# A change to a kernel

A Trainium2 kernel in Tile for eight cores. Each change is traced through the code before it is run; then its result is given, and at the end why.

## The inputs

From the reference program:

~~~python
kernel_name = 'mk_macaron_d1_jaxref_r4_767e16'
_drawn_inputs = setup_float32
def setup_float32(seed: int=0):
    np.random.seed(seed)
    _w = jnp.asarray
    def _L0_attn_setup():
        import jax, jax.numpy as jnp
        import numpy as np
        EMBED = 256
        HEADS = 16
        key = jax.random.key(0)
        ks = jax.random.split(key, 6)
        N, S = (1, 1024)
        half = EMBED // 2
        x = jax.random.normal(ks[0], (N, S, EMBED), dtype=jnp.float32)
        Wq = jax.random.normal(ks[1], (half, half), dtype=jnp.float32) * 0.02
        Wk = jax.random.normal(ks[2], (half, half), dtype=jnp.float32) * 0.02
        Wv = jax.random.normal(ks[3], (half, half), dtype=jnp.float32) * 0.02
        Wo = jax.random.normal(ks[4], (EMBED, half), dtype=jnp.float32) * 0.02
        bo = jnp.zeros((EMBED,), dtype=jnp.float32)
        return {'x': x, 'Wq': Wq, 'Wk': Wk, 'Wv': Wv, 'Wo': Wo, 'bo': bo}
    _L0_attn_in = _L0_attn_setup()
    def _L0_ffn_setup():
        import jax, jax.numpy as jnp
        import numpy as np
        B, N, D = (4, 512, 256)
        SPARSITY = 0.01
        key = jax.random.key(0)
        k1, k2, k3 = jax.random.split(key, 3)
        x = jax.random.normal(k1, (B, N, D), dtype=jnp.float32)
        spatial = jax.random.normal(k2, (D, D), dtype=jnp.float32) * 0.02
        freq = jnp.fft.fft(spatial, axis=-1)
        k = int(D * SPARSITY)
        mag = jnp.abs(freq)
        kth = jax.lax.top_k(mag, k)[0][:, -1:]
        w_sparse = jnp.where(mag >= kth, freq, 0.0 + 0j)
        bias = jax.random.normal(k3, (D,), dtype=jnp.float32) * 0.01
        return {'x': x, 'w_freq_real': jnp.real(w_sparse).astype(jnp.float32), 'w_freq_imag': jnp.imag(w_sparse).astype(jnp.float32), 'bias': bias}
    _L0_ffn_in = _L0_ffn_setup()
    _d = {'L0_attn_x': _L0_attn_in['x'], 'L0_attn_Wq': _L0_attn_in['Wq'], 'L0_attn_Wk': _L0_attn_in['Wk'], 'L0_attn_Wv': _L0_attn_in['Wv'], 'L0_attn_Wo': _L0_attn_in['Wo'], 'L0_attn_bo': _L0_attn_in['bo'], 'L0_ffn_w_freq_real': _L0_ffn_in['w_freq_real'], 'L0_ffn_w_freq_imag': _L0_ffn_in['w_freq_imag'], 'L0_ffn_bias': _L0_ffn_in['bias']}
    _x0 = _d['L0_attn_x']
    _d['L0_attn_x'] = jax.random.normal(jax.random.fold_in(jax.random.key(0), 1), (8, 512, 256), dtype=_x0.dtype)
    del _x0
    return _d
def setup_float32(seed=0):
    import zlib
    import numpy as np
    out = dict(_drawn_inputs(seed))
    spreads = {'L0_attn_bo': (0.0, 0.1)}
    factors = {'L0_attn_Wq': 8.0,
     'L0_attn_Wk': 8.0,
     'L0_attn_Wv': 8.0,
     'L0_attn_Wo': 8.0,
     'L0_ffn_bias': 6.884}
    for name, (base, spread) in spreads.items():
        noise = np.random.default_rng([zlib.crc32(name.encode()), seed]).standard_normal(out[name].shape)
        drawn = base * np.exp(spread * noise) if base else spread * noise
        out[name] = jnp.asarray(drawn.astype(out[name].dtype))
    for name, factor in factors.items():
        out[name] = (out[name] * factor).astype(out[name].dtype)
    return out
def setup_inputs():
    return {k: jnp.asarray(v).astype(jnp.bfloat16) for k, v in setup_float32(0).items()}
~~~

## The kernel

This version passes the check below. Lines that stand in the diff are not repeated here, as marked.

~~~python
import numpy as np
import ml_dtypes
import concourse.bass as bass
import concourse.tile as tile
from concourse import mybir
BF = mybir.dt.bfloat16
F32 = mybir.dt.float32
ALU = mybir.AluOpType
ACTF = mybir.ActivationFunctionType
# ... lines 10 to 285 stand in the diff
~~~

## The check

Each version is built for the chip and then run in the instruction-level simulator with its race detector on. The run must end, and the outputs must be finite and agree with the reference within bounds. A version can fail by a data race, a semaphore race, a deadlock, NaN or inf, wrong values, a read of memory that it has not written, or a refusal by the build. The simulator fills memory that was never written with NaN and refuses most reads of bytes that still belong to an earlier tile. Tile gives a tile its slot at its first write; tiles of one tag take their slots in the order in which the code first writes them, while other ready work may be reordered; a deadlock over slots is found when the kernel is built. The race detector takes semaphore waits and drains, with what follows from them, as order. Queue order serves between TensorE's matmuls and transposes, except in the row-tile case below; on another engine it does not order a compute instruction's write after an earlier compute instruction's read, whatever the distance. It also counts as data races, when nothing orders them, two engines on one PSUM bank and 32-partition quadrant, reads included; two matmuls from different row tiles of one tiling mode into one bank and quadrant; and two Pool instructions in which different Q7 cores both read or both write the same 16 partitions, the cores being counted from each operand's start partition. A wait on an engine's compute instruction covers its earlier compute instructions. Most reads of SBUF or PSUM bytes last written under another tensor's name are refused, padding included.

## Change 1, to the kernel above

~~~diff
--- before.py
+++ after.py
@@ -10,276 +10,381 @@
 PSUM = bass.MemoryType.PSUM
 S, D, HD = 512, 256, 128
 EPS = 1e-5
+BANK = 2048
 def input_shard_spec():
     return {"L0_attn_x": (("core_a", "core_b", "hbm"), None, None)}
 def _dft_table():
     n = np.arange(256)
     th = 2.0 * np.pi * ((n[:, None] * n[None, :]) % 256) / 256.0
     c, s = np.cos(th), np.sin(th)
-    return np.concatenate([s, c, -s], axis=1).astype(ml_dtypes.bfloat16)
+    c1 = c.copy()
+    c1[0, :] = 0.0
+    first = np.concatenate([c1[:128], s[:128]], axis=1)
+    second = np.concatenate([c[128:], s[128:]], axis=1)
+    return np.concatenate([first, second, c[:128]], axis=1).astype(ml_dtypes.bfloat16)
 def _small_table():
-    ident = np.eye(128)
     p = np.arange(128)
-    head_mask = ((p[:, None] % 32) // 8 == np.arange(4)[None, :]).astype(np.float64)
-    pad = np.zeros((128, 4))
-    return np.concatenate([ident, head_mask, pad], axis=1).astype(ml_dtypes.bfloat16)
+    diags = [np.diag(((p % 32) // 8 == j).astype(np.float64)) for j in range(4)]
+    rows = np.zeros((128, 128))
+    rows[0, :] = 0.5
+    rows[1, :] = 1.0
+    return np.concatenate([np.eye(128)] + diags + [rows], axis=1).astype(ml_dtypes.bfloat16)
 def kernel(tc, ins, outs):
     nc = tc.nc
     x_in, out = ins["L0_attn_x"], outs[0]
     dft = nc.inline_tensor(_dft_table(), "dft_table")
     small = nc.inline_tensor(_small_table(), "small_table")
-    blocks = [(0, 256), (256, 128), (384, 128)]
     groups = [list(range(8))]
+    ET = mybir.EngineType
     with (
         tc.sbuf_pool(name="const", bufs=1) as cp,
         tc.sbuf_pool(name="work", bufs=1) as wp,
-        tc.sbuf_pool(name="ptiles", bufs=8) as pp,
+        tc.sbuf_pool(name="ptiles", bufs=12) as pp,
+        tc.sbuf_pool(name="tail", bufs=2) as tp,
+        tc.tile_pool(name="psum", bufs=1, space=PSUM) as ps,
+        tc.manual_schedule(engines={ET.PE, ET.Activation, ET.DVE, ET.Pool}),
     ):
+        def bank(name, b, shape, dtype=F32):
+            return ps.tile(shape, dtype, name=name, offset=b * BANK)
         nc.scalar.preload_act_table_set("natural_log_exp_and_others")
-        xs = cp.tile([128, 4, D], BF, name="xs")
+        cs = cp.tile([128, 1280], BF, name="cs")
+        wr = cp.tile([128, 2, D], BF, name="wr")
+        wi = cp.tile([128, 2, D], BF, name="wi")
+        xs = [cp.tile([128, 2, D], BF, name=f"xs{h}") for h in range(2)]
+        sm = cp.tile([128, 768], BF, name="sm")
         xv = x_in[0].rearrange("(t p) d -> p t d", p=128)
-        nc.sync.dma_start(out=xs[:, 0:2, :], in_=xv[:, 0:2, :])
-        wri = cp.tile([128, 2, 2, D], BF, name="wri")
-        nc.scalar.dma_start(out=wri[:, :, 0, :], in_=ins["L0_ffn_w_freq_real"].rearrange("(t p) o -> p t o", p=128))
-        nc.scalar.dma_start(out=wri[:, :, 1, :], in_=ins["L0_ffn_w_freq_imag"].rearrange("(t p) o -> p t o", p=128))
-        cs = cp.tile([128, 2, 768], BF, name="cs")
-        dv = dft.rearrange("(t p) c -> p t c", p=128)
-        nc.sync.dma_start(out=cs[:, 0, :], in_=dv[:, 0, :])
-        nc.scalar.dma_start(out=cs[:, 1, :], in_=dv[:, 1, :])
-        nc.sync.dma_start(out=xs[:, 2:4, :], in_=xv[:, 2:4, :])
-        sm = cp.tile([128, 136], BF, name="sm")
-        nc.gpsimd.dma_start(out=sm[:], in_=small[:, :])
-        ident = sm[:, 0:128]
+        nc.sync.dma_start(out=cs[:, 0:512], in_=dft[:, 0:512])
+        nc.scalar.dma_start(out=wr[:], in_=ins["L0_ffn_w_freq_real"].rearrange("(t p) o -> p t o", p=128))
+        nc.sync.dma_start(out=wi[:], in_=ins["L0_ffn_w_freq_imag"].rearrange("(t p) o -> p t o", p=128))
+        nc.scalar.dma_start(out=cs[:, 512:1024], in_=dft[:, 512:1024])
+        nc.sync.dma_start(out=xs[0][:], in_=xv[:, 0:2, :])
+        nc.scalar.dma_start(out=xs[1][:], in_=xv[:, 2:4, :])
+        nc.sync.dma_start(out=sm[:], in_=small[:, :])
+        nc.scalar.dma_start(out=cs[:, 1024:1280], in_=dft[:, 1024:1280])
+        rows = cp.tile([2, D], BF, name="rows")
+        nc.gpsimd.dma_start(out=rows[0:1, :], in_=ins["L0_ffn_bias"][None, :])
+        nc.gpsimd.dma_start(out=rows[1:2, :], in_=ins["L0_attn_bo"][None, :])
         wqkv = cp.tile([128, 3, HD], BF, name="wqkv")
         for i, n in enumerate(["L0_attn_Wq", "L0_attn_Wk", "L0_attn_Wv"]):
             nc.gpsimd.dma_start(out=wqkv[:, i, :], in_=ins[n][:, :])
         wo = cp.tile([128, 2, HD], BF, name="wo")
         nc.sync.dma_start(out=wo[:], in_=ins["L0_attn_Wo"].rearrange("(t p) h -> p t h", p=128))
-        bias_b = cp.tile([128, 2, D], BF, name="bias_b")
-        nc.sync.dma_start(out=bias_b[:, 0, :], in_=ins["L0_ffn_bias"][None, :].to_broadcast((128, D)))
-        nc.sync.dma_start(out=bias_b[:, 1, :], in_=ins["L0_attn_bo"][None, :].to_broadcast((128, D)))
+        bias_b = cp.tile([128, D], BF, name="bias_b")
+        nc.sync.dma_start(out=bias_b[:], in_=ins["L0_ffn_bias"][None, :].to_broadcast((128, D)))
+        bo_b = cp.tile([128, D], BF, name="bo_b")
+        nc.sync.dma_start(out=bo_b[:], in_=ins["L0_attn_bo"][None, :].to_broadcast((128, D)))
+        ident = sm[:, 0:128]
+        diags = sm[:, 128:640]
+        consts = sm[0:2, 640:768]
+        warm = cp.tile([128, 512], BF, name="warm")
+        nc.vector.memset(warm[:], 0.0)
         eps_t = cp.tile([128, 1], F32, name="eps_t")
         nc.vector.memset(eps_t[:], EPS)
+        nhalf = cp.tile([128, 1], F32, name="nhalf")
+        nc.vector.memset(nhalf[:], -0.5)
         vm = cp.tile([128, 4, 4, HD], BF, name="vm")
-        nc.gpsimd.memset(vm[:], 0.0)
         om = cp.tile([128, 4, HD], BF, name="om")
-        nc.gpsimd.memset(om[:], 0.0)
+        nc.vector.memset(vm[:], 0.0)
+        nc.vector.memset(om[:], 0.0)
         for j in range(4):
-            nc.gpsimd.memset(om[:, j, :].rearrange("p (c e) -> p c e", e=32)[:, :, 8 * j : 8 * j + 8], 1.0)
-        hm = cp.tile([128, 4], F32, name="hm")
-        nc.vector.tensor_copy(out=hm[:], in_=sm[:, 128:132])
-        nc.vector.memset(wri[0:1, 0, :, :], 0.0)
+            nc.vector.memset(om[:, j, :].rearrange("p (c e) -> p c e", e=32)[:, :, 8 * j : 8 * j + 8], 1.0)
         hb = cp.tile([128, D], F32, name="hb")
-        nc.gpsimd.tensor_scalar(out=hb[:], in0=bias_b[:, 0, :], scalar1=0.5, scalar2=0.0, op0=ALU.mult, op1=ALU.add)
-        xhb = wp.tile([128, 4, D], F32, name="xhb")
-        z1 = wp.tile([128, 4, D], BF, name="z1")
-        z1t = wp.tile([128, 2, S], BF, name="z1t")
-        mm_w = wp.tile([128, 2, D], BF, name="mm_w")
+        z1 = [wp.tile([128, D], BF, name=f"z1_{t}") for t in range(4)]
+        z1t = [wp.tile([128, 2, 256], BF, name=f"z1t{h}") for h in range(2)]
+        mm_w = [wp.tile([128, D], BF, name=f"mm_w{i}") for i in range(2)]
         womat = wp.tile([128, 2 * D], BF, name="womat")
-        wqkvt = wp.tile([128, 3, HD], BF, name="wqkvt")
-        at = wp.tile([128, 2, 512], BF, name="at")
-        x1 = wp.tile([128, 4, D], F32, name="x1")
-        x1b = wp.tile([128, 4, D], F32, name="x1b")
-        x1c = wp.tile([128, 4, D], BF, name="x1c")
+        wqm = wp.tile([128, 512], BF, name="wqm")
+        wkvt = wp.tile([128, 2, HD], BF, name="wkvt")
+        win = wp.tile([128, 2, D], BF, name="win")
+        at = [wp.tile([128, 512], BF, name=f"at{i}") for i in range(2)]
+        x1c = [wp.tile([128, D], BF, name=f"x1c{t}") for t in range(4)]
         x1ct = wp.tile([128, 2, S], BF, name="x1ct")
-        z2 = wp.tile([128, 4, HD], BF, name="z2")
-        z2t = wp.tile([128, S], BF, name="z2t")
-        qt = wp.tile([128, S], BF, name="qt")
-        ktm = wp.tile([128, 4, S], BF, name="ktm")
-        st1 = wp.tile([128, 4, 6], F32, name="st1")
-        mv1 = wp.tile([128, 4, 2], F32, name="mv1")
-        rs1 = wp.tile([128, 4, 1], F32, name="rs1")
-        st2 = wp.tile([128, 4, 6], F32, name="st2")
-        mv2 = wp.tile([128, 4, 2], F32, name="mv2")
-        rs2 = wp.tile([128, 4, 1], F32, name="rs2")
-        def rstd(dst, mv):
-            nc.scalar.activation(dst, mv, ACTF.Ln, bias=eps_t[:])
-            nc.scalar.activation(dst, dst, ACTF.Exp, scale=-0.5)
-        with tc.tile_pool(name="ps_pro", bufs=1, space=PSUM) as ps:
-            for t in range(4):
-                nc.vector.bn_stats(out=st1[:, t, :], in_=xs[:, t, :])
-                nc.vector.bn_aggr(out=mv1[:, t, :], in_=st1[:, t, :])
-                rstd(rs1[:, t, :], mv1[:, t, 1:2])
-                nc.vector.tensor_scalar(
-                    out=z1[:, t, :], in0=xs[:, t, :], scalar1=mv1[:, t, 0:1], scalar2=rs1[:, t, :],
-                    op0=ALU.subtract, op1=ALU.mult,
-                )
-                nc.gpsimd.tensor_add(out=xhb[:, t, :], in0=xs[:, t, :], in1=hb[:])
+        z2 = [wp.tile([128, HD], BF, name=f"z2_{t}") for t in range(4)]
+        z2t = [wp.tile([128, n], BF, name=f"z2t_{i}") for i, n in enumerate((128, 128, 256))]
+        kt_s = [wp.tile([128, n], BF, name=f"kt_{i}") for i, n in enumerate((128, 128, 256))]
+        qm = [wp.tile([128, 4, 128], BF, name=f"qm{b}") for b in range(4)]
+        mv1 = [wp.tile([128, 2, 2], F32, name=f"mv1_{h}") for h in range(2)]
+        rs1 = [wp.tile([128, 2], F32, name=f"rs1_{h}") for h in range(2)]
+        mv2 = [wp.tile([128, 2], F32, name=f"mv2_{t}") for t in range(4)]
+        rs2 = [wp.tile([128, 1], F32, name=f"rs2_{t}") for t in range(4)]
+        def z2t_of(t):
+            return z2t[t][:] if t < 2 else z2t[2][:, (t - 2) * 128 : (t - 1) * 128]
+        def k_of(t):
+            return kt_s[t][:] if t < 2 else kt_s[2][:, (t - 2) * 128 : (t - 1) * 128]
+        def rstd(dst, var, on_act=True):
+            if on_act:
+                nc.scalar.activation(dst, var, ACTF.Ln, bias=eps_t[:])
+                nc.scalar.activation(dst, dst, ACTF.Exp, scale=-0.5)
+            else:
+                nc.gpsimd.tensor_scalar(out=dst, in0=var, scalar1=EPS, scalar2=1.0, op0=ALU.add, op1=ALU.mult)
+                nc.gpsimd.tensor_tensor(out=dst, in0=dst, in1=nhalf[:], op=ALU.pow)
+        def stats(dst, src, name):
+            st = wp.tile([128, 6], F32, name=name)
+            nc.vector.bn_stats(out=st[:], in_=src)
+            return lambda: nc.vector.bn_aggr(out=dst, in_=st[:])
+        def xhat(t):
+            h, n = divmod(t, 2)
+            nc.vector.tensor_scalar(
+                out=z1[t][:], in0=xs[h][:, n, :], scalar1=mv1[h][:, n, 0:1], scalar2=rs1[h][:, n : n + 1],
+                op0=ALU.subtract, op1=ALU.mult,
+            )
+        def mm(out_, lhsT, rhs, start, stop, **kw):
+            nc.tensor.matmul(out_, lhsT=lhsT, rhs=rhs, start=start, stop=stop, skip_group_check=True, **kw)
+        wps = bank("wps", 0, [128, 512])
+        for _ in range(5):
+            mm(wps[:], warm[:, 0:128], warm[:], True, True)
+        nc.vector.tensor_scalar(out=win[:], in0=wi[:], scalar1=-1.0, scalar2=None, op0=ALU.mult)
+        pa = [bank(f"pa{i}", i, [128, 512]) for i in range(2)]
+        for kt in range(2):
+            c0 = 512 * kt
             for ot in range(2):
-                pa = ps.tile([128, 512], F32, name="pa", tag="pa", bufs=2)
+                mm(pa[ot][:], wr[:, kt, ot * 128 : ot * 128 + 128], cs[:, c0 : c0 + 512], kt == 0, False)
+            for ot in range(2):
                 osl = slice(ot * 128, ot * 128 + 128)
-                for n, (kt, ri) in enumerate([(0, 0), (0, 1), (1, 0), (1, 1)]):
-                    rhs = cs[:, kt, 256:768] if ri == 0 else cs[:, kt, 0:512]
-                    nc.tensor.matmul(pa[:], lhsT=wri[:, kt, ri, osl], rhs=rhs, start=n == 0, stop=n == 3)
-                nc.scalar.copy(out=at[:, ot, 0:256], in_=pa[:, 0:256])
-                nc.vector.tensor_copy(out=at[:, ot, 256:512], in_=pa[:, 256:512])
-            pm = ps.tile([128, 2, D], F32, name="pm")
+                mm(pa[ot][:, 0:256], wi[:, kt, osl], cs[:, c0 + 256 : c0 + 512], False, kt == 1)
+                mm(pa[ot][:, 256:512], win[:, kt, osl], cs[:, c0 : c0 + 256], False, kt == 1)
+        ag = [stats(mv1[0][:, n, :], xs[0][:, n, :], f"st1_{n}") for n in range(2)]
+        ag[0]()
+        ag[1]()
+        rstd(rs1[0][:], mv1[0][:, :, 1])
+        ag2 = stats(mv1[1][:, 0, :], xs[1][:, 0, :], "st1_2")
+        xhat(0)
+        xhat(1)
+        ag3 = stats(mv1[1][:, 1, :], xs[1][:, 1, :], "st1_3")
+        ag2()
+        ag3()
+        rstd(rs1[1][:], mv1[1][:, :, 1])
+        nc.scalar.copy(out=at[0][:], in_=pa[0][:])
+        nc.scalar.copy(out=at[1][:], in_=pa[1][:])
+        def z1_transpose(h):
+            pt = bank(f"pt{h}", 3, [128, 4, 128], BF)
+            for n in range(2):
+                for dt in range(2):
+                    nc.tensor.transpose(pt[:, 2 * dt + n, :], z1[2 * h + n][:, dt * 128 : dt * 128 + 128], ident)
+            nc.scalar.copy(out=z1t[h][:], in_=pt[:].rearrange("p (d n) f -> p d (n f)", d=2))
+        z1_transpose(0)
+        pm = [bank(f"pm{i}", 4 + i, [128, D]) for i in range(2)]
+        for n, (ot, ri) in enumerate([(0, 1), (0, 0), (1, 1), (1, 0)]):
             for jt in range(2):
-                for n, (ot, ri) in enumerate([(0, 0), (0, 1), (1, 0), (1, 1)]):
-                    lo = ri * 256 + jt * 128
-                    rhs = cs[:, ot, 512:768] if ri == 1 else cs[:, ot, 256:512]
-                    nc.tensor.matmul(
-                        pm[:, jt, :], lhsT=at[:, ot, lo : lo + 128], rhs=rhs,
-                        start=n == 0 and jt == 0, stop=n == 3, skip_group_check=True,
-                    )
-            nc.scalar.mul(out=mm_w[:, 0, :], in_=pm[:, 0, :], mul=0.5 / 256)
+                lo = ri * 256 + jt * 128
+                if ri == 1:
+                    rhs = cs[:, 512 * ot + 256 : 512 * ot + 512]
+                else:
+                    rhs = cs[:, 1024:1280] if ot == 0 else cs[:, 512:768]
+                mm(pm[jt][:], at[ot][:, lo : lo + 128], rhs, n == 0, n == 3)
+        xhat(2)
+        nc.scalar.mul(out=mm_w[0][:], in_=pm[0][:], mul=0.5 / 256)
+        nc.vector.tensor_scalar(out=mm_w[1][:], in0=pm[1][:], scalar1=0.5 / 256, scalar2=None, op0=ALU.mult)
+        xhat(3)
+        x1t = [bank("x1_0", 6, [128, D]), bank("x1_1", 7, [128, D]), bank("x1_23", 4, [128, 2, D])]
+        x1 = [x1t[0][:], x1t[1][:], x1t[2][:, 0, :], x1t[2][:, 1, :]]
+        def x1_pre(t, dst, with_bo, start):
+            h, n = divmod(t, 2)
+            mm(dst, ident, xs[h][:, n, :], start, False)
+            r = 2 if with_bo else 1
+            mm(dst, consts[0:r, :], rows[0:r, :], False, False)
+        def x1_main(t, dst, stop):
+            h, n = divmod(t, 2)
+            for dt in range(2):
+                mm(dst, z1t[h][:, dt, n * 128 : n * 128 + 128], mm_w[dt][:], False, stop and dt == 1)
+        pwq = bank("pwq", 0, [128, 512])
+        mm(pwq[:], wqkv[:, 0, :], diags, True, True)
+        pw = bank("pw", 2, [128, 256], BF)
+        for i in range(2):
+            nc.tensor.transpose(pw[:, i * 128 : i * 128 + 128], wqkv[:, 1 + i, :], ident)
+        for t in range(2):
+            x1_pre(t, x1[t], False, True)
+        for t in range(2):
+            x1_main(t, x1[t], True)
+        nc.scalar.copy(out=wqm[:], in_=pwq[:])
+        z1_transpose(1)
+        for t in (2, 3):
+            x1_pre(t, x1[t], False, t == 2)
+        for t in (2, 3):
+            x1_main(t, x1[t], True)
+        def ln2(t):
+            a = stats(mv2[t][:], x1[t], f"st2_{t}")
+            a()
+            rstd(rs2[t][:], mv2[t][:, 1:2], t < 2)
+        def z2_of(t):
             nc.vector.tensor_scalar(
-                out=mm_w[:, 1, :], in0=pm[:, 1, :], scalar1=0.5 / 256, scalar2=None, op0=ALU.mult
+                out=z2[t][:], in0=x1[t][:, 0:HD], scalar1=mv2[t][:, 0:1], scalar2=rs2[t][:],
+                op0=ALU.subtract, op1=ALU.mult,
             )
-            for t in range(4):
-                pt = ps.tile([128, 2, 128], BF, name="pt", tag="pt", bufs=2)
-                for dt in range(2):
-                    nc.tensor.transpose(pt[:, dt, :], z1[:, t, dt * 128 : dt * 128 + 128], ident)
-                nc.vector.tensor_copy(out=z1t[:, :, t * 128 : t * 128 + 128], in_=pt[:])
-            pw = ps.tile([128, 5, 128], BF, name="pw")
-            for i in range(3):
-                nc.tensor.transpose(pw[:, i, :], wqkv[:, i, :], ident)
-            for i in range(2):
-                nc.tensor.transpose(pw[:, 3 + i, :], wo[:, i, :], ident)
-            nc.scalar.copy(out=wqkvt[:], in_=pw[:, 0:3, :])
-            nc.scalar.copy(out=womat[:, 0:256], in_=pw[:, 3:5, :].rearrange("p a b -> p (a b)"))
-            pz = ps.tile([128, 4, HD], BF, name="pz")
-            for t in range(4):
-                pf = ps.tile([128, D], F32, name="pf", tag="pa", bufs=2)
-                for dt in range(2):
-                    nc.tensor.matmul(
-                        pf[:], lhsT=z1t[:, dt, t * 128 : t * 128 + 128], rhs=mm_w[:, dt, :], start=dt == 0, stop=dt == 1
-                    )
-                nc.vector.tensor_add(out=x1[:, t, :], in0=pf[:], in1=xhb[:, t, :])
-                nc.vector.bn_stats(out=st2[:, t, :], in_=x1[:, t, :])
-                nc.vector.bn_aggr(out=mv2[:, t, :], in_=st2[:, t, :])
-                rstd(rs2[:, t, :], mv2[:, t, 1:2])
-                nc.vector.tensor_scalar(
-                    out=z2[:, t, :], in0=x1[:, t, 0:HD], scalar1=mv2[:, t, 0:1], scalar2=rs2[:, t, :],
-                    op0=ALU.subtract, op1=ALU.mult,
-                )
-                nc.tensor.transpose(pz[:, t, :], z2[:, t, :], ident)
-                nc.scalar.copy(out=z2t[:, t * 128 : t * 128 + 128], in_=pz[:, t, :])
-            pq = ps.tile([128, S], F32, name="pq", tag="pa", bufs=2)
-            nc.tensor.matmul(pq[:], lhsT=wqkvt[:, 0, :], rhs=z2t[:], start=True, stop=True)
-            nc.scalar.copy(out=qt[:], in_=pq[:])
-            pk = ps.tile([128, S], F32, name="pk", tag="pa", bufs=2)
-            nc.tensor.matmul(pk[:], lhsT=wqkvt[:, 1, :], rhs=z2t[:], start=True, stop=True)
+        ln2(0)
+        ln2(1)
+        z2_of(0)
+        z2_of(1)
+        nc.scalar.copy(out=wkvt[:], in_=pw[:, 0:256].rearrange("p (a b) -> p a b", a=2))
+        ln2(2)
+        def z2_transpose(b, tiles):
+            pz = bank(f"pz{tiles[0]}", b, [128, len(tiles), 128], BF)
+            for n, t in enumerate(tiles):
+                nc.tensor.transpose(pz[:, n, :], z2[t][:], ident)
+            return pz
+        pz = z2_transpose(0, [0])
+        nc.scalar.copy(out=z2t[0][:], in_=pz[:, 0, :])
+        pq = [bank(f"pq0_{i}", 1 + i, [128, 2, 128]) for i in range(2)]
+        pk = bank("pk0", 3, [128, 128])
+        for i in range(2):
+            for j in range(2):
+                jj = 2 * i + j
+                mm(pq[i][:, j, :], wqm[:, jj * 128 : jj * 128 + 128], z2t[0][:], j == 0, True)
+            if i == 0:
+                mm(pk[:], wkvt[:, 0, :], z2t[0][:], True, True)
+        nc.vector.tensor_copy(out=qm[0][:, 0:2, :], in_=pq[0][:])
+        nc.scalar.copy(out=kt_s[0][:], in_=pk[:])
+        nc.scalar.copy(out=qm[0][:, 2:4, :], in_=pq[1][:])
+        blocks = [(0, 128), (128, 128), (256, 128), (384, 128)]
+        units = [(b, kt, ip) for b in range(4) for kt in range(4) for ip in range(2)]
+        slots = [0, 1, 0, 1, 0, 1] + [(2, 0, 1)[i % 3] for i in range(26)]
+        pts = {}
+        def emit_e(u):
+            if u >= len(units):
+                return
+            b, kt, ip = units[u]
+            e = bank(f"e{u}", 2 * slots[u], [128, 2, 512])
+            for a in range(2):
+                rsl = slice(32 * (2 * ip + a), 32 * (2 * ip + a) + 32)
+                mm(e[:, a, :], k_of(kt)[rsl, :], qm[b][rsl, :, :].rearrange("p j q -> p (j q)"), True, True)
+            p = pp.tile([128, 2, 512], BF, name="p", tag="p")
+            nc.scalar.activation(p[:], e[:], ACTF.Exp, scale=0.25)
+            pts[u] = p
+        def emit_av(n, od):
+            b, kt, _ = units[2 * n]
+            p = (pts.pop(2 * n), pts.pop(2 * n + 1))
             for j in range(4):
-                nc.vector.tensor_scalar(
-                    out=ktm[:, j, :], in0=pk[:], scalar1=hm[:, j : j + 1], scalar2=None, op0=ALU.mult
-                )
-            pv = ps.tile([128, 4, HD], F32, name="pv", tag="pm")
-            for kt in range(4):
-                nc.tensor.matmul(
-                    pv[:, kt, :], lhsT=z2t[:, kt * 128 : kt * 128 + 128], rhs=wqkvt[:, 2, :],
-                    start=kt == 0, stop=True, skip_group_check=True,
-                )
+                for kind in range(2):
+                    for i in range(4):
+                        csl = slice(32 * i, 32 * i + 32)
+                        lhsT = vm[:, j, kt, csl] if kind == 0 else om[:, j, csl]
+                        mm(
+                            od[csl, kind, :], lhsT, p[i // 2][:, i % 2, j * 128 : j * 128 + 128],
+                            kt == 0 and j == 0 and kind == 0, True, tile_position=(0, 32 * i),
+                        )
+        emit_e(0)
+        emit_e(1)
+        pz = z2_transpose(5, [1])
+        nc.vector.tensor_copy(out=z2t[1][:], in_=pz[:, 0, :])
+        ln2(3)
+        pk = bank("pk1", 5, [128, 128])
+        mm(pk[:], wkvt[:, 0, :], z2t[1][:], True, True)
+        nc.vector.tensor_copy(out=kt_s[1][:], in_=pk[:])
+        z2_of(2)
+        z2_of(3)
+        pz = z2_transpose(5, [2, 3])
+        emit_e(2)
+        nc.vector.tensor_copy(out=z2t[2][:], in_=pz[:].rearrange("p a b -> p (a b)"))
+        def evac_v(t0, pv):
             for j in range(4):
                 nc.vector.tensor_copy(
-                    out=vm[:, j, :, :].rearrange("p t (c e) -> p (t c) e", e=32)[:, :, 8 * j : 8 * j + 8],
+                    out=vm[:, j, t0 : t0 + 2, :].rearrange("p t (c e) -> p (t c) e", e=32)[:, :, 8 * j : 8 * j + 8],
                     in_=pv[:].rearrange("p t (c e) -> p (t c) e", e=32)[:, :, 8 * j : 8 * j + 8],
                 )
-            pwm = ps.tile([128, D], F32, name="pwm", tag="pw")
+        def value(t0, b):
+            pv = bank(f"pv{t0}", b, [128, 2, HD])
+            for n in range(2):
+                mm(pv[:, n, :], z2t_of(t0 + n), wkvt[:, 1, :], n == 0, True)
+            return pv
+        def centred(t):
+            nc.vector.scalar_tensor_tensor(
+                out=x1c[t][:], in0=x1[t], scalar=mv2[t][:, 0:1], in1=bo_b[:], op0=ALU.subtract, op1=ALU.add
+            )
+        def queries(b, bk):
+            pq_ = bank(f"pq{b}", bk, [128, 4, 128])
+            for j in range(4):
+                mm(pq_[:, j, :], wqm[:, j * 128 : j * 128 + 128], z2t_of(b), j == 0, True)
+            nc.vector.tensor_copy(out=qm[b][:], in_=pq_[:])
+        pk = bank("pk23", 5, [128, 256])
+        mm(pk[:], wkvt[:, 0, :], z2t[2][:], True, True)
+        nc.vector.tensor_copy(out=kt_s[2][:], in_=pk[:])
+        emit_e(3)
+        pv = value(0, 5)
+        evac_v(0, pv)
+        centred(0)
+        centred(1)
+        emit_e(4)
+        pv = value(2, 5)
+        evac_v(2, pv)
+        centred(2)
+        centred(3)
+        def wo_m():
+            pwm = bank("pwm", 7, [128, 2 * D])
             for et in range(2):
-                nc.tensor.matmul(pwm[:], lhsT=wo[:, et, :], rhs=mm_w[:, et, :], start=et == 0, stop=et == 1)
-            nc.vector.tensor_copy(out=womat[:, 256:512], in_=pwm[:])
-        with (
-            tc.tile_pool(name="ps_e", bufs=3, space=PSUM) as pe,
-            tc.tile_pool(name="ps_o", bufs=1, space=PSUM) as po,
-            tc.tile_pool(name="ps_m", bufs=1, space=PSUM) as pmisc,
-            tc.sbuf_pool(name="tail", bufs=2) as tp,
-        ):
+                mm(pwm[:, et * 128 : et * 128 + 128], wo[:, et, :], ident, et == 0, True)
+            for et in range(2):
+                mm(pwm[:, D:], wo[:, et, :], mm_w[et][:], False, et == 1)
+            nc.vector.tensor_copy(out=womat[:], in_=pwm[:])
+        def x1c_transpose(dt):
+            pc = bank(f"pc{dt}", 7, [128, S], BF)
             for t in range(4):
-                nc.gpsimd.tensor_add(out=x1b[:, t, :], in0=x1[:, t, :], in1=bias_b[:, 1, :])
-                nc.vector.tensor_scalar(
-                    out=x1c[:, t, :], in0=x1b[:, t, :], scalar1=mv2[:, t, 0:1], scalar2=None, op0=ALU.subtract
-                )
+                nc.tensor.transpose(pc[:, t * 128 : t * 128 + 128], x1c[t][:, dt * 128 : dt * 128 + 128], ident)
+            nc.vector.tensor_copy(out=x1ct[:, dt, :], in_=pc[:])
+        def norm(b, od):
+            src_d, src_o = od[:, 1, :], od[:, 0, :]
+            if b < 3:
+                ods = tp.tile([128, 2, 128], F32, name="ods", tag="ods")
+                nc.vector.tensor_copy(out=ods[:], in_=od[:])
+                src_d, src_o = ods[:, 1, :], ods[:, 0, :]
+            rd = tp.tile([128, 128], F32, name="rd", tag="rd")
+            nc.vector.reciprocal(out=rd[:], in_=src_d)
+            att = tp.tile([128, 128], BF, name="att", tag="att")
+            nc.vector.tensor_mul(out=att[:], in0=src_o, in1=rd[:])
+            return att
+        pxs = {}
+        def finish_pre(t):
+            px = bank(f"px{t}", 7, [128, 2, D])
+            x1_pre(t, px[:, 0, :], True, True)
+            x1_main(t, px[:, 0, :], False)
             for dt in range(2):
-                pc = pmisc.tile([128, S], BF, name="pc", tag="misc")
-                for t in range(4):
-                    nc.tensor.transpose(pc[:, t * 128 : t * 128 + 128], x1c[:, t, dt * 128 : dt * 128 + 128], ident)
-                nc.vector.tensor_copy(out=x1ct[:, dt, :], in_=pc[:])
-            for b, (q0, qn) in enumerate(blocks):
-                nk = 512 // qn
-                od = po.tile([128, 2, 256], F32, name="od", tag="od")
-                units = []
-                for j in range(4):
-                    for kg in range(4 // nk):
-                        for ip in range(2):
-                            units.append((j, kg, ip))
-                nav = [0]
-                def emit_e(u):
-                    j, kg, ip = u
-                    e = pe.tile([128, 2, 512], F32, name="e", tag="e")
-                    for k2 in range(nk):
-                        kt = kg * nk + k2
-                        for a in range(2):
-                            i = 2 * ip + a
-                            nc.tensor.matmul(
-                                e[:, a, k2 * qn : k2 * qn + qn],
-                                lhsT=ktm[32 * i : 32 * i + 32, j, kt * 128 : kt * 128 + 128],
-                                rhs=qt[32 * i : 32 * i + 32, q0 : q0 + qn],
-                                start=k2 == 0, stop=True, skip_group_check=True,
-                            )
-                    p = pp.tile([128, 2, 512], BF, name="p", tag="p")
-                    nc.scalar.activation(p[:], e[:], ACTF.Exp, scale=0.25)
-                    return p
-                def emit_av(u, p):
-                    j, kg, ip = u
-                    for k2 in range(nk):
-                        kt = kg * nk + k2
-                        first = j == 0 and kg == 0 and k2 == 0
-                        for a in range(2):
-                            i = 2 * ip + a
-                            csl = slice(32 * i, 32 * i + 32)
-                            nc.tensor.matmul(
-                                od[csl, 0, 0:qn], lhsT=vm[:, j, kt, csl], rhs=p[:, a, k2 * qn : k2 * qn + qn],
-                                start=first, stop=True, skip_group_check=True, tile_position=(0, 32 * i),
-                            )
-                            nc.tensor.matmul(
-                                od[csl, 1, 0:qn], lhsT=om[:, j, csl], rhs=p[:, a, k2 * qn : k2 * qn + qn],
-                                start=False, stop=True, skip_group_check=True, tile_position=(0, 32 * i),
-                            )
-                prev = None
-                for u in units:
-                    p = emit_e(u)
-                    if prev is not None:
-                        emit_av(*prev)
-                    prev = (u, p)
-                emit_av(*prev)
-                rd = tp.tile([128, 256], F32, name="rd", tag="rd")
-                nc.vector.reciprocal(out=rd[:, 0:qn], in_=od[:, 1, 0:qn])
-                att = tp.tile([128, 256], BF, name="att", tag="att")
-                nc.vector.tensor_mul(out=att[:, 0:qn], in0=od[:, 0, 0:qn], in1=rd[:, 0:qn])
-                for tt in range(qn // 128):
-                    t = q0 // 128 + tt
-                    px = pmisc.tile([128, 2, D], F32, name="px", tag="misc")
-                    for dt in range(2):
-                        nc.tensor.matmul(
-                            px[:, 1, :], lhsT=x1ct[:, dt, t * 128 : t * 128 + 128], rhs=mm_w[:, dt, :],
-                            start=dt == 0, stop=False, skip_group_check=True,
-                        )
-                    nc.tensor.matmul(
-                        px[:].rearrange("p a b -> p (a b)"), lhsT=att[:, tt * 128 : tt * 128 + 128], rhs=womat[:],
-                        start=False, stop=True, skip_group_check=True,
-                    )
-                    x2 = tp.tile([128, D], F32, name="x2", tag="x2")
-                    nc.vector.tensor_add(out=x2[:], in0=px[:, 0, :], in1=x1b[:, t, :])
-                    st3 = tp.tile([128, 6], F32, name="st3", tag="st3")
-                    mv3 = tp.tile([128, 2], F32, name="mv3", tag="mv3")
-                    rs3 = tp.tile([128, 1], F32, name="rs3", tag="rs3")
-                    nc.vector.bn_stats(out=st3[:], in_=x2[:])
-                    nc.vector.bn_aggr(out=mv3[:], in_=st3[:])
-                    rstd(rs3[:], mv3[:, 1:2])
-                    x2h = tp.tile([128, D], F32, name="x2h", tag="x2h")
-                    nc.vector.tensor_add(out=x2h[:], in0=x2[:], in1=hb[:])
-                    ob = wp.tile([128, D], BF, name=f"ob{t}")
-                    nc.vector.scalar_tensor_tensor(
-                        out=ob[:], in0=px[:, 1, :], scalar=rs3[:], in1=x2h[:], op0=ALU.mult, op1=ALU.add
-                    )
-                    ev = wp.tile([128, 8, D], BF, name=f"ev{t}")
-                    with tc.collective(replica_groups=groups, shared_outs=[ev[:]], sems=1) as cc:
-                        (recv,) = cc.sems
-                        inc = cc.remote_dma_broadcast_einops(
-                            ev[:], ob[:], remote_sem=recv, repeat="R p f -> S p R f"
-                        )
-                        cc.wait_inc(recv, inc, acquire=[ev[:]])
-                    nc.sync.dma_start(
-                        out=out[:, t * 128 : t * 128 + 128, :].rearrange("r p d -> p r d"), in_=ev[:]
-                    )
+                mm(px[:, 1, :], x1ct[:, dt, t * 128 : t * 128 + 128], mm_w[dt][:], False, False)
+            pxs[t] = px
+        def finish(t, att):
+            px = pxs.pop(t)
+            mm(px[:].rearrange("p a b -> p (a b)"), att[:], womat[:], False, True)
+            st3 = tp.tile([128, 6], F32, name="st3", tag="st3")
+            mv3 = tp.tile([128, 2], F32, name="mv3", tag="mv3")
+            rs3 = tp.tile([128, 1], F32, name="rs3", tag="rs3")
+            x2h = tp.tile([128, D], F32, name="x2h", tag="x2h")
+            ob = wp.tile([128, D], BF, name=f"ob{t}")
+            nc.vector.bn_stats(out=st3[:], in_=px[:, 0, :])
+            nc.vector.bn_aggr(out=mv3[:], in_=st3[:])
+            rstd(rs3[:], mv3[:, 1:2], t == 3)
+            nc.vector.tensor_add(out=x2h[:], in0=px[:, 0, :], in1=hb[:])
+            nc.vector.scalar_tensor_tensor(
+                out=ob[:], in0=px[:, 1, :], scalar=rs3[:], in1=x2h[:], op0=ALU.mult, op1=ALU.add
+            )
+            ev = wp.tile([128, 8, D], BF, name=f"ev{t}")
+            with tc.collective(replica_groups=groups, shared_outs=[ev[:]], sems=1) as cc:
+                (recv,) = cc.sems
+                inc = cc.remote_dma_broadcast_einops(ev[:], ob[:], remote_sem=recv, repeat="R p f -> S p R f")
+                cc.wait_inc(recv, inc, acquire=[ev[:]])
+            nc.sync.dma_start(out=out[:, t * 128 : t * 128 + 128, :].rearrange("r p d -> p r d"), in_=ev[:])
+        od = None
+        att = None
+        for n in range(16):
+            b, kt, _ = units[2 * n]
+            emit_e(2 * n + 3) if n else None
+            emit_e(2 * n + 4) if n else None
+            if kt == 0:
+                od = bank(f"od{b}", 6, [128, 2, 128])
+            emit_av(n, od)
+            if n == 0:
+                queries(1, 7)
+                nc.gpsimd.tensor_scalar(out=hb[:], in0=bias_b[:], scalar1=0.5, scalar2=0.0, op0=ALU.mult, op1=ALU.add)
+            elif n == 1:
+                wo_m()
+            elif n == 2:
+                x1c_transpose(0)
+            elif n == 3:
+                x1c_transpose(1)
+            elif n in (4, 8):
+                queries(n // 4 + 1, 7)
+            if n in (5, 9, 12):
+                finish_pre((n - 1) // 4 - 1 if n < 12 else 2)
+            if n in (6, 10, 13):
+                finish(n // 4 - 1, att)
+            if kt == 3:
+                att = norm(b, od)
+        finish_pre(3)
+        finish(3, att)
~~~

### Trace

1. Hunks in order.
 - `_dft_table`: now [128,1280], holding c1|s, c|s and c of rows 0-127; row 0 of c1 is zero.
 - `_small_table`: ident, four diagonal masks, and constant rows 0.5 and 1.0 at columns 640:768.
 - Pools: one PSUM pool addressed by `offset=b * BANK`, manual order on PE, ACT, DVE and Pool, and `p` with 12 slots.
 - Loads: `cs`, `wr`, `wi`, `xs[h]`, `rows`, `bo_b`. Memsets move to DVE; `warm` and `nhalf` are new.
 - Prologue: `pa`, `pm`, `x1t`, `pwq`, `pw`, `pt`, `pz`, `pq`, `pk` and `pv`, over banks 0 to 7.
 - Attention: 32 units in slots of two banks, `od` in bank 6, bank 7 shared by the rest.
 - Tail: `finish_pre` and `finish` accumulate the residual in `px`.

2. Is the new transform the same one? The old first half was wr·c + wi·s, and the second wi·c − wr·s, with weight row 0 zeroed. Now `wr` multiplies [c1|s], `wi` adds s to 0:256, and `win` = −wi adds −wi·c1 to 256:512. The first half is unchanged and the second is negated. Row 0 of s is zero and row 0 of c1 is zero, so weight row 0 drops out without the memset. In stage two the negated half multiplies s rather than −s, and the sign returns. The cosine operand for ot=0 is `cs[:, 1024:1280]`, which keeps row 0 equal to 1; for ot=1 it is `cs[:, 512:768]`. Equal.

3. Written-bits in `pa` and `pm`. The matmul with `kt == 0` starts each `pa` bank over all 512 columns; later ones add. `pm[0]` and `pm[1]` lie in banks 4 and 5, so `n == 0` starts in separate banks. No group clears another.

4. The residual by PE. `x1_pre` writes ident.T @ xs, then `consts[0:1]` times `rows[0:1]`, that is 0.5·bias; `x1_main` adds z1t·mm_w. This is the old `pf + xhb`. In bank 4, t=2 starts and t=3 does not: `x1_pre(t, x1[t], False, t == 2)`. Both pre-groups come before the mains. t=2's start clears the whole bank's bits, so t=3's columns overwrite first and then add. The Trainium skill's PSUM page states that rule for groups in disjoint columns.
 Does the K=1 matmul among K=128 ones count as another row tile? It uses rows 0-31, and its neighbours in that bank use a full-height tile, which is another tiling mode. The conflict named is between row tiles of one mode, and the two consts matmuls of x1_23 share row tile 0. No conflict of the stated kind.

5. Bank lifetimes, in program order.
 - Bank 0: wps, pa0 (read into at[0]), pwq (read into wqm), pz0 (read into z2t[0]), e0. wps has no reader, but pa0 follows it on PE at the same full tile.
 - Bank 1: pa1, pq0_0 (read into qm[0]), e0.
 - Bank 2: pw (read into wkvt before pq0_1), pq0_1, e1.
 - Bank 3: pt0, pt1, pk0, e1, each copied out before the next.
 - Bank 4: pm0, x1_23, last read by `centred(3)` before the loop; e6 comes at n=1.
 - Bank 5: pm1, pz1, pk1, pz2, pk23, pv0, pv2, each evacuated first; then e6.
 - Bank 6: x1_0 until `centred(0)`, then od0 to od3.
 - Bank 7: x1_1 until `centred(1)`, pq1, pwm, pc0, pc1, pq2, px0, pq3, px1, px2, px3. `finish(0)` is at n=6 and queries(3) at n=8; `finish(1)` at n=10 precedes px2 at n=12; `finish(2)` at n=13 precedes px3.
 No old tile is used after its successor's first write, so program order is a valid order and no slot cycle arises.

6. Units: u = 8b + 2kt + ip. Slots run 0,1,0,1,0,1, then 2,0,1 repeating. Each e spans banks 2s and 2s+1, and its two row tiles write one bank each. e7 (ip=1, slot 0) writes with row tile 64 where e4 used row tile 0. Is queue order insufficient there? Exp of e4 reads between them, and e7's reuse of the bank waits on that read, which waited on e4's matmuls. That closes it.

7. Readiness. e0 to e4 precede the loop; trip n issues 2n+3 and 2n+4. e2 needs kt_s[1] and e4 needs kt_s[2], both copied earlier. Block 1 starts with u=8 at n=2, with queries(1) at n=0; block 2 with u=16 at n=6, after n=4; block 3 with u=24 at n=10, after n=8. At n=14, u=31 is issued and 32 returns; n=15 pops 30 and 31. At most five `p` tiles are live against 12 slots.

8. Mask moved from keys to queries. `pwq` = Wq.T @ diags gives four copies of the transposed Wq, each with one head's output columns kept. So qm[:, j, :] is zero outside rows of heads j, and a 32-row product with unmasked k yields the same score. `p[i // 2][:, i % 2, j * 128 ...]` selects ip=i//2, a=i%2, and matches `vm[:, j, kt, csl]`.

9. `od` flags. At kt=0, j=0, kind=0, each i starts its own quadrant; kind=1 comes after all four starts in the other 128 columns, with bits clear, and overwrites. All others add. `norm` copies od for b<3 before od of b+1; for b=3 DVE reads PSUM through one tensor operand at a time.

10. Tail. `px[:, 0, :]` starts the bank; `px[:, 1, :]` then overwrites and adds; the 512-wide `womat` matmul adds to both halves. The content is x + 0.5·bias + bo + main + att·Wo, equal to the old x2. `womat` is formed in pwm: et=0 starts, the others find clear bits, and the fold into `pwm[:, D:]` adds at et=1. att is made at n=3, 7, 11, 15 and used at n=6, 10, 13 and the end, within two slots. `hb` is written at n=0, before its first read.

11. Operand legality. Pool's arithmetic touches only SBUF: mv2, mv3, rs, nhalf, bias_b, hb. PSUM writes by PE are fp32 or bf16 transposes of bf16. `centred` and `ob` have one PSUM tensor input. Pool `ALU.pow` on tensor_tensor: the Trainium skill does not say whether it is accepted. Its operands are fp32 [128,1] from partition 0, and the arithmetic is (var+eps)^−0.5, finite since var+eps is positive.

12. Collective: send, receive semaphore and `acquire=[ev[:]]` are as before, one ev per t, in the same order on every core. Pool's extra rstd precedes each send and depends on nothing later.

13. No fault was found. The riskiest new access is the reuse of banks by raw offset, especially e6 over x1_23 and pv2; it is closed by `centred(3)` and `evac_v(2, pv)` preceding e6. Pool pow and the K=1 matmuls remain small risks. The forecast is that the version should pass.

Verdict before the run: it passes the check (chance of passing: 77 in 100).

### Result

The version passed the check.

## Why change 1 passed

A near version deadlocked:

~~~text
concourse.bass_interp.DeadlockException: Deadlock detected!
Tile pq0_1_315 (needed by I-320, InstMatmult from kernel.py::132) is waiting for a slot of tag 'offset=4096 bytes=2048 bufs=1 align_bytes=32' of pool 'psum' (bufs=1); all of that tag's slots are held by pw_265.
If the tiles on a line above must be live at the same time, raise bufs= for their tag or give some of them another tag.
If tiles on the same bytes must be live at the same time, give one of them other bytes, for example with offset= or a larger ring window.
Core 0, ins I-321, InstMatmult from kernel.py::132 deadlocked waiting for instruction I-320, InstMatmult from kernel.py::132 to start in instruction I-321
[cut]
~~~

From that version to this one:

~~~diff
--- before.py
+++ after.py
@@ -190,9 +190,7 @@
         pwq = bank("pwq", 0, [128, 512])
         mm(pwq[:], wqkv[:, 0, :], diags, True, True)
-        pw = bank("pw", 2, [128, 512], BF)
+        pw = bank("pw", 2, [128, 256], BF)
         for i in range(2):
             nc.tensor.transpose(pw[:, i * 128 : i * 128 + 128], wqkv[:, 1 + i, :], ident)
-        for i in range(2):
-            nc.tensor.transpose(pw[:, 256 + i * 128 : 384 + i * 128], wo[:, i, :], ident)
         for t in range(2):
             x1_pre(t, x1[t], False, True)
@@ -311,11 +309,11 @@
         centred(2)
         centred(3)
-        def transposed_wo():
-            nc.vector.tensor_copy(out=womat[:, 0:256], in_=pw[:, 256:512])
         def wo_m():
-            pwm = bank("pwm", 7, [128, D])
+            pwm = bank("pwm", 7, [128, 2 * D])
             for et in range(2):
-                mm(pwm[:], wo[:, et, :], mm_w[et][:], et == 0, et == 1)
-            nc.vector.tensor_copy(out=womat[:, 256:512], in_=pwm[:])
+                mm(pwm[:, et * 128 : et * 128 + 128], wo[:, et, :], ident, et == 0, True)
+            for et in range(2):
+                mm(pwm[:, D:], wo[:, et, :], mm_w[et][:], False, et == 1)
+            nc.vector.tensor_copy(out=womat[:], in_=pwm[:])
         def x1c_transpose(dt):
             pc = bank(f"pc{dt}", 7, [128, S], BF)
@@ -374,5 +372,4 @@
             if n == 0:
                 queries(1, 7)
-                transposed_wo()
                 nc.gpsimd.tensor_scalar(out=hb[:], in0=bias_b[:], scalar1=0.5, scalar2=0.0, op0=ALU.mult, op1=ALU.add)
             elif n == 1:
~~~

The easiest place to break was bank 2, which `pw` and then `pq0_1` occupy through one-slot offset tags. The rule, from the message and the stated slot behaviour, is that `pq0_1` gets the slot at its first write, which needs every reader of `pw` done. Here the only reader is the `wkvt` copy on ACT, written before the `pq` matmuls and depending on nothing after them. So the slot comes free, and program order, which `tc.manual_schedule` keeps on PE, ACT, DVE and Pool, is a workable order.

The near version kept the transposed `wo` in `pw[:, 256:512]`, and `transposed_wo()` read it on DVE only in loop trip 0. Its run stopped with `pq0_1_315` waiting for the offset=4096 slot held by `pw_265`. The message does not print the closing edge. Likely it is this: before that read, DVE has the `z2t[1]` copy, whose transpose follows the `pq0_1` matmul on PE. The matmul therefore waits for a read that waits for the matmul.

The passing version drops that half of `pw` and makes the transposed `wo` inside `pwm` in bank 7 at trip 1, with one copy into `womat` straight after. By then `queries(1, 7)` has been copied out.

The trace in hindsight. The forecast was right. Step 5 decided it: "pw (read into wkvt before pq0_1)" is the very line the near version broke, though step 13 ranked `e6` as riskier.

False in step 7: "trip n issues 2n+3 and 2n+4"; trip 0 issues nothing, since both calls are guarded by `if n`. False in step 8: "each with one head's output columns kept"; each mask keeps 4 of 16 heads, 8 columns in each 32-column group, 32 in all. False in step 12: "Pool's extra rstd precedes each send"; `t == 3` puts the last on ACT, so three of four.

The pass settles, for the build and simulator, step 11's doubt over Pool `ALU.pow` and step 4's over the K=1 matmuls; neither is settled for the chip.

To carry over. When PSUM banks are placed by offset under a manual schedule, list every reader of each tile and check that the last one does not stand, on its in-order engine, behind work that needs the bank's next tile.
